# A change to a kernel

A Trainium2 kernel in raw Bass. Each change is traced through the code before it is run; then its result is given, and at the end why.

## The inputs

The reference program's inputs, by name, type and shape:

~~~text
x: float32 [6250, 256]
src: int32 [106250]
dst: int32 [106250]
edge_attr_128: float32 [106250, 128]
edge_weight1: float32 [106250, 1]
node_vec1: float32 [6250, 1]
node_vec1_n2: float32 [6250, 1]
L0_gnn_W1: float32 [256, 512]
L0_gnn_b1: float32 [512]
L0_gnn_g1: float32 [512]
L0_gnn_bt1: float32 [512]
L0_gnn_W2: float32 [512, 256]
L0_gnn_b2: float32 [256]
L0_gnn_g2: float32 [256]
L0_gnn_bt2: float32 [256]
L0_gnn_eps_gin: float32 []
L1_gnn_Wq: float32 [256, 256]
L1_gnn_bq: float32 [256]
L1_gnn_Wk: float32 [256, 256]
L1_gnn_bk: float32 [256]
L1_gnn_Wv: float32 [256, 256]
L1_gnn_bv: float32 [256]
L1_gnn_Wo: float32 [256, 256]
L1_gnn_bo: float32 [256]
L2_gnn_z_in: float32 [512, 256]
L2_gnn_z_out: float32 [512, 256]
L2_gnn_W_cent: float32 [1, 256]
L2_gnn_b_cent: float32 [256]
L2_gnn_W_vor: float32 [1, 256]
L2_gnn_b_vor: float32 [256]
L2_gnn_W_sum: float32 [128, 256]
L2_gnn_b_sum: float32 [256]
L3_gnn_W_in: float32 [256, 256]
L3_gnn_b_in: float32 [256]
L3_gnn_W_out: float32 [256, 256]
L3_gnn_b_out: float32 [256]
L3_gnn_W_ih: float32 [768, 512]
L3_gnn_b_ih: float32 [768]
L3_gnn_W_hh: float32 [768, 256]
L3_gnn_b_hh: float32 [768]
~~~

## The kernel

This version passes the check below. Parts that the changes do not touch are left out, as marked.

~~~python
import numpy as np
import concourse.bass as bass
from concourse import mybir
from contextlib import ExitStack
F32 = mybir.dt.float32
BF16 = mybir.dt.bfloat16
I32 = mybir.dt.int32
ALU = mybir.AluOpType
ACT = mybir.ActivationFunctionType
AX = mybir.AxisListType
P = 128
N, D, E, EA = 6250, 256, 106250, 128
HID = 2 * D
HEADS, HD = 8, 32
SCALE = 1.0 / float(np.sqrt(HD))
EPS = 1e-5
NW = -(-N // P)
NPAD = NW * P
TAIL = N - (NW - 1) * P
NC = -(-E // P) + 1
U = 16
IT = -(-(NC - 1 + NW - 1) // U)
STEPS = IT * U
ROWS = -(-STEPS // P) * P
RT = ROWS // P
HALF = U // 2
QUAD = 4
BEHIND = 8
AW = D + HEADS
GROUPS = P // HEADS
GS = STEPS // GROUPS
SCAN = GS * P
PAD_DST = 1 << 20
BIG = 1e30
LOW = -1e37
PLACES = 4
BANKS = 4
BANK = 512
NODE_BITS = 63
STEP_BITS = 1023
HERE = NODE_BITS - 1
KEY = 2.0 ** 110
OCT = 8
OCTS = NC // OCT
BIN_OCTS = STEPS // OCT
EW = EA + 1
ER = EA + 2
FIRST_OCTS = 18
# ... lines 49 to 55 stand in the diff
DEGMAX = 511
assert (NW - 1 - 4) % 4 == 0
assert NW <= NODE_BITS and STEPS + 1 <= STEP_BITS
assert NC % OCT == 0 and STEPS % OCT == 0 and OCTS % 2 == 0
assert NC % U == 0 and NODE_BITS % U == U - 1
assert STEPS % GROUPS == 0 and STEPS >= NC - 1 + NW - 1 + 0
class Kit:
    pass
def sbuf(nc, ctx, name, shape, dt=F32):
    return ctx.enter_context(nc.sbuf_tensor(name, shape, dt))
class Arena:
    def __init__(self, region):
        self.region, self.at = region, 0
    def take(self, shape, dt=F32):
        words = int(np.prod(shape[1:])) * (2 if dt == BF16 else 4)
        words = -(-words // 4)
        part = self.region[0:shape[0], self.at:self.at + words]
        self.at += words
        assert self.at <= self.region.shape[1], (self.at, self.region.shape)
        if dt != F32:
            part = part.bitcast(dt)
        if len(shape) == 3:
            part = part.rearrange("p (a b) -> p a b", a=shape[1])
        if len(shape) == 4:
            part = part.rearrange("p (a b c) -> p a b c", a=shape[1], b=shape[2])
        return part
def psum(nc, ctx, name, shape, dt=F32):
    return ctx.enter_context(nc.psum_tensor(name, shape, dt))
def sems(nc, k, *names):
    new = [nc.alloc_semaphore(n) for n in names]
    k.stage_sems += new
    return new
def end_stage(nc, k):
    nc.clear_and_free_semaphores(k.stage_sems)
    k.stage_sems = []
    nc.all_engine_barrier()
def load_steps(nc, engine, row, it):
    return nc.values_load_multi_w_load_instructions(
        row[0:1, bass.ds(it * U, U)], engines=[engine.engine], min_val=1, max_val=NW,
        skip_runtime_bounds_check_because="the tables hold one more than a block of nodes")[1]
def load_ends(nc, engine, ends):
    groups = [nc.values_load_multi_w_load_instructions(
# ... lines 98 to 101 left out
def load_lasts(nc, engine, row, group):
    return nc.values_load_multi_w_load_instructions(
        row[0:1, bass.ds(group * U, U)], engines=[engine.engine], min_val=2, max_val=STEPS + 1,
        skip_runtime_bounds_check_because="the row holds two more than a number of a step")[1]
def relay_chunk(nc, sp, lasts, row, c, s_row, row0, s_here, s_sum, s_used):
    sp.wait_ge(s_row[c % U], row0 + 16 * (c // U + 1))
    sp.sem_inc(s_here, 1)
# ... lines 109 to 111 left out
def relay_used(nc, sp, lasts, row, c, s_sum, s_used):
# ... lines 113 to 115 left out
    sp.sem_inc(s_used, 1)
# ... lines 117 to 121 left out
def bank_of(block, width):
    return bass.ds((block % BANKS) * BANK, width)
def clear_banks(pe, k, sums, zeros, s_sum, s_free):
    for b in range(BANKS):
        pe.matmul(sums[:, b * BANK:(b + 1) * BANK], zeros[:, 0:P], zeros[:, :], start=True, stop=True)
    pe.sem_inc(s_free, BANKS)
    pe.sem_inc(s_sum, 1)
def push(pe, k, spare):
    ones = k.ones.bitcast(BF16)
    pe.matmul(spare, ones[:, 0:1], ones[:, 0:1], start=True, stop=True)
def take_banks(act, k, ends, sums, width, place, s_sum, s_taken, s_free, turn=0):
    for w in range(NW):
        at = (w + 1 + turn) % BANKS * BANK
        act.wait_ge(s_sum, (ends[w] & STEP_BITS) + turn * STEPS)
        act.copy(place(w), sums[:, at:at + width]).then_inc(s_taken, 1)
        act.wait_ge(s_taken, turn * NW + w + 1)
        act.copy(sums[:, at:at + width], k.zero[:, 0:1].to_broadcast([P, width])).then_inc(s_free, 1)
def compare(dve, k, out, rows, columns):
    if rows is None:
        rows = k.iota_row[:, :].unsqueeze(1).to_broadcast([P, QUAD, P])
    return dve.tensor_tensor(out, rows, columns.unsqueeze(2).to_broadcast([P, QUAD, P]), ALU.is_equal)
def step_tables(nc, k, dst_rows, src_rows, x_rows):
    with ExitStack() as ctx:
        room = Arena(k.big[:, :])
# ... lines 146 to 171 left out
        (s_last, s_x, s_const, s_ident, s_lastf, s_lastb, s_count, s_ended, s_wps, s_chunk, s_gat, s_rel, s_rows,
         s_turn, s_tab, s_dve, s_place, s_lasts) = sems(
# ... lines 174 to 193 left out
        def _(pool):
            iota = lambda out, pattern, base, mult: pool.iota(
                out, pattern, base=base, channel_multiplier=mult, allow_small_or_imprecise_dtypes=True)
            pool.memset(k.ident[:, :], 0.0).then_inc(s_ident, 1)
            pool.memset(k.ones[:, :], 1.0).then_inc(s_const, 1)
# ... lines 199 to 212 left out
            pool.affine_select(out=k.above[:, :], in_=k.ones[:, :], compare_op=ALU.is_gt, fill=0.0, base=0,
                               pattern=[[1, P]], channel_multiplier=-1).then_inc(s_const, 1)
            pool.wait_ge(s_chunk, 1)
            for t in range(RT):
                for table, rows in ((dst_i, dst_rows), (src_i, src_rows)):
                    pool.indirect_dma_start(table[:, t, :], None, rows,
                                            bass.IndirectOffsetOnAxis(ap=chunk_i[:, t:t + 1], axis=0)).then_inc(s_gat, 16)
            pool.wait_ge(s_gat, 32 * RT)
        @block.tensor
        def _(pe):
            pe.wait_ge(s_const, 10)
            pe.wait_ge(s_lastf, 1)
            for h in range(2):
                pe.matmul(last_ps[:, h, 0:HB], k.ones[0:1, 0:NW - 1], last_f[:, h * HB:(h + 1) * HB],
                          start=True, stop=True).then_inc(s_lastb, 1)
            pe.wait_ge(s_ended, 1)
            for h in range(2):
                pe.matmul(wrow_ps[:, h, 0:HR], k.ones[0:NW - 1, 0:1], ended[:, h * HR:(h + 1) * HR],
                          start=True, stop=True).then_inc(s_wps, 1)
            for t in range(RT):
                pe.matmul(wcol_ps[:, t:t + 1], ended[:, t * P:(t + 1) * P], k.ones[0:NW - 1, 0:1],
                          start=True, stop=True).then_inc(s_wps, 1)
            for h in range(2):
                pe.matmul(last_ps[0:1, h, 0:HB], k.ones[0:NW - 1, 0:1], ahead[:, h * HB:(h + 1) * HB],
# ... lines 237 to 239 left out
            for t in range(RT):
                for n, rows in enumerate((dst_f, src_f)):
# ... lines 242 to 246 left out
        def _(dve):
# ... lines 248 to 265 left out
            dve.tensor_scalar(base_col[:, :], win_col[:, :], float(P), None, ALU.mult).then_inc(s_dve, 1)
            dve.tensor_tensor(chunk_f[:, :], step_col[:, :], win_col[:, :], ALU.subtract).then_inc(s_dve, 1)
# ... lines 268 to 270 left out
            for h in range(2):
                half = slice(h * HB, (h + 1) * HB)
                dve.scalar_tensor_tensor(out=k.lasts[:, half], in0=step_no[0:1, half], scalar=float(NW + 1),
                                         in1=last_ps[0:1, h, 0:HB], op0=ALU.add, op1=ALU.subtract).then_inc(s_lasts, 1)
            dve.wait_ge(s_gat, 32 * RT)
            for t in range(RT):
                dve.tensor_scalar(dst_f[:, t, :], dst_i[:, t, :], base_col[:, t:t + 1], None,
                                  ALU.subtract).then_inc(s_rel, 1)
# ... lines 279 to 284 left out
                dve.tensor_scalar(key_f[:, t, :], key_f[:, t, :], base_col[:, t:t + 1], KEY,
                                  ALU.add, ALU.mult).then_inc(s_rel, 1)
# ... lines 287 to 292 left out
def bin_positions(nc, k, ctx, room):
    hot = room.take([P, 2, OCT, NW], BF16)
    above = room.take([P, P], BF16)
    ones = room.take([P, 2], BF16)
# ... lines 297 to 300 left out
    room = k.binning
# ... lines 302 to 313 left out
    spread = [psum(nc, ctx, f"bp_spread{i}", [P, 512]) for i in range(2)]
    s_fill, s_filled, s_key, s_hot, s_counted, s_line, s_start, s_wins, s_spread, s_taken, s_row, s_wide = sems(
# ... lines 316 to 326 left out
    def tensor(pe):
        pe.wait_ge(s_key, 2)
        def count_bins(g):
            pe.wait_ge(s_hot, g + 1)
            for j in range(OCT):
                c = g * OCT + j
                ins = pe.matmul(counts[0:NW, c * 2 // NC, c % (NC // 2):c % (NC // 2) + 1], hot[:, g % 2, j, :],
                                ones[:, 0:1], start=True, stop=True)
            ins.then_inc(s_counted, 1)
        def first_chunks():
            pe.wait_ge(s_line, 5)
            pe.matmul(spread[0][0:NW, 0:1], k.above[0:NW, 0:NW], chunks, start=True, stop=True).then_inc(s_start, 1)
# ... lines 339 to 366 left out
    def vector(dve):
# ... lines 368 to 388 left out
        def widen(g):
            if g >= 2:
                dve.wait_ge(s_spread, g - 1)
            dve.tensor_tensor(wide[:, g % 2, :, :], k.ident[0:NW, 0:NW].unsqueeze(1).to_broadcast([NW, OCT, NW]),
                              base[:, g * OCT:(g + 1) * OCT].unsqueeze(2).to_broadcast([NW, OCT, NW]),
                              ALU.mult).then_inc(s_wide, 1)
# ... lines 395 to 440 left out
    def finish(dve):
        dve.wait_ge(s_taken, 2 * OCTS)
        at = k.place
        part = bin_i
# ... lines 445 to 455 left out
def first_gather(nc, k, table):
    width = D + 1
    with ExitStack() as ctx:
        room = Arena(k.side)
# ... lines 460 to 480 left out
        def _(sp):
            sp.sem_inc(s_here, HERE)
# ... lines 483 to 527 left out
def node_window(w):
    return bass.ds(w * D, D)
def sum_window(w, width=D):
    return bass.ds(w * AW, width)
def over_windows(engine, *stages, slots=2):
    lead = -(-(slots + max(lag for _, lag in stages)) // PLACES) * PLACES
    def place(n):
        for function, lag in stages:
            if 0 <= n - lag < NW:
                function(n - lag, (n - lag) % slots, TAIL if n - lag == NW - 1 else P)
    for n in range(lead):
        place(n)
    for turn in range(0, (NW - 1 - lead) // PLACES):
        for part in range(PLACES):
            for function, lag in stages:
                function(turn * PLACES + (lead + part - lag), (part - lag) % slots, P)
    for n in range(NW - 1, NW + max(lag for _, lag in stages)):
        place(n)
def early(w, n):
    return isinstance(w, int) and w < n
def row_moments(dve, k, x, stats, chain, base):
    dve.bn_stats(stats[:, 0:6], x).then_inc(chain, 1)
    dve.wait_ge(chain, base + 1)
    dve.sem_inc(k.s_hold, 1)
    return dve.bn_aggr(stats[:, 6:8], stats[:, 0:6])
def gin_mlp(nc, k, a):
    with ExitStack() as ctx:
# ... lines 555 to 561 left out
        room = Arena(fixed.region[:, fixed.at:])
# ... lines 563 to 577 left out
        s_w, s_eps, s_z, s_zps, s_zt, s_t, s_stat, s_kept, s_norm1, s_root = sems(
            nc, k, *(f"gina_{n}" for n in ("w", "eps", "z", "zps", "zt", "t", "stat", "kept", "norm1", "root")))
        s_w2, s_act1, s_x, s_u, s_usum, s_usq, s_tot, s_row, s_bc, s_all, s_tick = sems(
            nc, k, *(f"ginb_{n}" for n in ("w", "act1", "x", "u", "usum", "usq", "tot", "row", "bc", "all", "tick")))
        s_line, s_gate, s_lines, s_cols = sems(nc, k, *(f"ng_{n}" for n in ("line", "gate", "lines", "cols")))
        s_sent = sems(nc, k, *(f"ng_sent{n}" for n in range(GATE_SETS)))
        with nc.Block() as block:
            @block.sync
            def _(sp):
                sp.dma_start(w1[:, :, :], a["L0_gnn_W1"].rearrange("(c p) m -> p c m", p=P)).then_inc(s_w, 16)
                sp.dma_start(eps1[:, :], a["L0_gnn_eps_gin"].to_broadcast([P, 1])).then_inc(s_w, 16)
                for n, name in enumerate(("W_cent", "b_cent", "W_vor", "b_vor")):
                    sp.dma_start(lines[:, n, :], a[f"L2_gnn_{name}"].to_broadcast([P, D])).then_inc(s_lines, 16)
                sp.dma_start(nodes_in[:, 0, :], a["node_vec1_n2"]).then_inc(s_lines, 16)
                sp.dma_start(nodes_in[:, 1, :], a["node_vec1"]).then_inc(s_lines, 16)
                load_oct(sp, k, 0)
                for n, name in enumerate(("L0_gnn_b1", "L0_gnn_g1", "L0_gnn_bt1")):
                    sp.dma_start(cols[:, n, :], a[name].rearrange("o (c p) -> p (o c)", p=P),
                                 allow_slow_non_contiguous=True).then_inc(s_cols, 16)
                def send(w, slot, nodes):
                    at = w % GATE_SETS
                    sp.wait_ge(s_gate, w + 1)
                    sp.dma_start(k.node_gates[w * P:(w + 1) * P, :], gates[:, 2 * at:2 * at + 2, :].rearrange(
                        "p n d -> p (n d)")).then_inc(s_sent[at], 16)
                def stage(w, slot, nodes):
                    if w == 0 or (w < NW - 1 and 3 * w // OCT != (3 * w - 3) // OCT):
                        load_oct(sp, k, 3 * w // OCT + 1)
                over_windows(sp, (send, 0), (stage, 0))
# ... lines 606 to 608 left out
            def _(pool):
                for g in range(FIRST_OCTS):
                    spread_oct(pool, k, g)
            @block.vector
            def _(dve):
                dve.tensor_copy(k.count_in[:, :], k.acc.rearrange("p (w d) -> p w d", d=AW)[:, :, D])
                dve.wait_ge(s_w, 32)
                dve.tensor_scalar(eps1[:, :], eps1[:, :], 1.0, None, ALU.add).then_inc(s_eps, 1)
                dve.wait_ge(s_eps, 1)
                def combine(w, slot, nodes):
                    if not early(w, 2):
                        dve.wait_ge(s_zps, w - 1)
                    dve.scalar_tensor_tensor(out=z[:, slot, :], in0=x[:, node_window(w)], scalar=eps1[:, 0:1],
                                             in1=k.acc[:, sum_window(w)], op0=ALU.mult, op1=ALU.add).then_inc(s_z, 1)
                def measure(w, slot, nodes):
                    dve.wait_ge(s_kept, 2 * w + 2)
                    for m in range(4):
                        here = halves(w)[m // 2][:, m % 2 * P:m % 2 * P + nodes]
                        ins = dve.bn_stats(stats[:, m, bass.ds(w * 6, 6)], here)
                    ins.then_inc(s_stat, 1)
                def line(w, slot, nodes):
                    if early(w, 1):
                        dve.wait_ge(s_lines, 16 * 6)
                    at = w % GATE_SETS
                    if w >= GATE_SETS:
                        dve.wait_ge(s_sent[at], 16 * (w // GATE_SETS))
                    for n in range(2):
                        dve.scalar_tensor_tensor(out=gates[:, at * 2 + n, :], in0=lines[:, 2 * n, :],
                                                 scalar=nodes_in[:, n, bass.ds(w, 1)], in1=lines[:, 2 * n + 1, :],
                                                 op0=ALU.mult, op1=ALU.add).then_inc(s_line, 1)
                over_windows(dve, (combine, 0), (measure, 2), (line, 1))
# ... lines 640 to 644 left out
                dve.wait_ge(s_root, 1)
# ... lines 646 to 648 left out
                dve.tensor_tensor(scale1[:, :], scale1[:, :], cols[:, 1, :], ALU.mult).then_inc(s_norm1, 1)
                dve.tensor_tensor(shift1[:, :], cols[:, 0, :], mean1[:, :], ALU.subtract).then_inc(s_norm1, 1)
                dve.wait_ge(s_norm1, 8)
                dve.tensor_tensor(shift1[:, :], shift1[:, :], scale1[:, :], ALU.mult).then_inc(s_norm1, 1)
# ... lines 653 to 655 left out
            def _(pe):
                def turn(w, slot, nodes):
                    pe.wait_ge(s_z, w + 1)
                    if not early(w, 2):
                        pe.wait_ge(s_zt, w - 1)
                    for c in range(2):
                        ins = pe.transpose(zps[slot][:, c * P:(c + 1) * P], z[:, slot, c * P:(c + 1) * P], k.ident[:, :])
                    ins.then_inc(s_zps, 1)
                def hidden(w, slot, nodes):
                    pe.wait_ge(s_zt, w + 1)
                    if not early(w, 2):
                        pe.wait_ge(s_kept, 2 * w - 2)
                    for m in range(4):
                        for c in range(2):
                            ins = pe.matmul(tps[slot][:, m * P:(m + 1) * P], w1[:, c, m * P:(m + 1) * P],
                                            zt[:, slot, c * P:(c + 1) * P], start=(c == 0), stop=(c == 1))
                    ins.then_inc(s_t, 1)
                pe.wait_ge(s_w, 32)
                over_windows(pe, (turn, 0), (hidden, 1))
            @block.scalar
            def _(act):
                def gate(w, slot, nodes):
                    act.wait_ge(s_line, w * 2 + 2)
                    here = gates[:, w % GATE_SETS * 2:w % GATE_SETS * 2 + 2, :]
                    act.activation(here, here, ACT.Sigmoid).then_inc(s_gate, 1)
                def copy_turned(w, slot, nodes):
                    act.wait_ge(s_zps, w + 1)
                    if not early(w, 2):
                        act.wait_ge(s_t, w - 1)
                    act.copy(zt[:, slot, :], zps[slot][:, 0:D]).then_inc(s_zt, 1)
                def keep(w, slot, nodes):
                    act.wait_ge(s_t, w + 1)
                    for h, here in enumerate(halves(w)):
                        act.copy(here, tps[slot][:, h * D:(h + 1) * D]).then_inc(s_kept, 1)
                over_windows(act, (keep, 2), (copy_turned, 0), (gate, 2))
                act.wait_ge(s_norm1, 4)
                act.activation(root1[:, :], moments[:, :, 1], ACT.Sqrt, bias=k.eps[:, 0:1]).then_inc(s_root, 1)
        room = Arena(fixed.region[:, fixed.at:])
# ... lines 694 to 698 left out
        part = room.take([P, 2, D])
# ... lines 700 to 702 left out
        with nc.Block() as block:
            @block.sync
            def _(sp):
                sp.dma_start(w2[:, :, :], a["L0_gnn_W2"].rearrange("(c p) m -> p c m", p=P)).then_inc(s_w2, 16)
                sp.dma_start(b2[:, :], a["L0_gnn_b2"].to_broadcast([P, D])).then_inc(s_w2, 16)
                sp.dma_start(g2[:, :], a["L0_gnn_g2"]).then_inc(s_w2, 16)
                sp.dma_start(bt2[:, :], a["L0_gnn_bt2"]).then_inc(s_w2, 16)
                for q in range(FIRST_OCTS + 1, MLP_OCTS + 2):
                    load_oct(sp, k, q)
            @block.gpsimd
            def _(pool):
                def spread(w, slot, nodes):
                    if w < 4 * SECOND_OCTS:
                        pool.wait_ge(s_act1, w + 1)
                        spread_part(pool, k, FIRST_OCTS + w // 4, w % 4 * 2, 2)
                over_windows(pool, (spread, 0))
            @block.vector
            def _(dve):
                dve.memset(total, 0.0).then_inc(s_tot, 2)
                dve.wait_ge(s_w2, 16 * 4)
                def close(w, slot, nodes):
                    dve.wait_ge(s_x, w + 1)
                    dve.tensor_tensor(part[:, slot, :], ups[slot][:, 0:D], x[:, node_window(w)], ALU.add).then_inc(s_u, 1)
                    dve.wait_ge(s_u, w + 1)
                    dve.tensor_tensor(k.acc[:, sum_window(w)], part[:, slot, :], b2[:, :], ALU.add).then_inc(s_usum, 1)
                def square(w, slot, nodes):
                    dve.wait_ge(s_usum, w + 1)
                    if not early(w, 2):
                        dve.wait_ge(s_tot, w * 2)
                    dve.sem_inc(s_tick, 1)
                    dve.tensor_tensor(squares[:, slot, :], k.acc[:, sum_window(w)], k.acc[:, sum_window(w)],
                                      ALU.mult).then_inc(s_usq, 1)
                def column_sums(w, slot, nodes):
                    dve.wait_ge(s_usq, w + 1)
                    dve.wait_ge(s_tot, w * 2 + 2)
                    dve.tensor_tensor(total[0:nodes, 0, :], total[0:nodes, 0, :], k.acc[0:nodes, sum_window(w)],
# ... lines 739 to 741 left out
                over_windows(dve, (close, 2), (square, 3), (column_sums, 4))
                mean, var, scale, shift = (row[:, n, :] for n in range(4))
                dve.wait_ge(s_all, 1)
                dve.tensor_scalar(mean, tot_ps[:, 0:D], 1.0 / N, None, ALU.mult).then_inc(s_row, 1)
                dve.wait_ge(s_row, 1)
                dve.tensor_tensor(scale, mean, mean, ALU.mult).then_inc(s_row, 1)
                dve.wait_ge(s_row, 2)
                dve.scalar_tensor_tensor(out=var, in0=tot_ps[:, D:2 * D], scalar=1.0 / N, in1=scale, op0=ALU.mult,
                                         op1=ALU.subtract).then_inc(s_row, 1)
                dve.wait_ge(s_row, 3)
                dve.tensor_scalar(var, var, 0.0, None, ALU.max).then_inc(s_row, 1)
                dve.wait_ge(s_root, 2)
                dve.reciprocal(var, shift).then_inc(s_row, 1)
                dve.wait_ge(s_row, 5)
                dve.tensor_tensor(scale, var, g2[:, :], ALU.mult).then_inc(s_row, 1)
                dve.wait_ge(s_row, 6)
                dve.tensor_tensor(mean, mean, scale, ALU.mult).then_inc(s_row, 1)
                dve.wait_ge(s_row, 7)
                dve.tensor_tensor(shift, bt2[:, :], mean, ALU.subtract).then_inc(s_row, 1)
                dve.wait_ge(s_bc, 1)
                dve.tensor_copy(k.norm2, bc_ps[:, :])
            @block.scalar
            def _(act):
                def activate(w, slot, nodes):
                    if not early(w, 2):
                        act.wait_ge(s_x, w - 1)
                    for m in range(4):
                        here = halves(w)[m // 2][:, m % 2 * P:(m % 2 + 1) * P]
                        ins = act.activation(act1[:, slot, m * P:(m + 1) * P], here, ACT.Relu, bias=shift1[:, m:m + 1],
                                             scale=scale1[:, m:m + 1])
                    ins.then_inc(s_act1, 1)
                over_windows(act, (activate, 0))
                act.wait_ge(s_row, 4)
                act.activation(row[:, 3, :], row[:, 1, :], ACT.Sqrt, bias=k.eps[0:1, 0:1]).then_inc(s_root, 1)
            @block.tensor
            def _(pe):
                pe.wait_ge(s_w2, 16 * 4)
                def product(w, slot, nodes):
                    pe.wait_ge(s_act1, w + 1)
                    if not early(w, 2):
                        pe.wait_ge(s_u, w - 1)
                    for m in range(4):
                        ins = pe.matmul(ups[slot][:, 0:D], act1[:, slot, m * P:(m + 1) * P], w2[:, m, :],
                                        start=(m == 0), stop=(m == 3))
                    ins.then_inc(s_x, 1)
                over_windows(pe, (product, 1))
                pe.wait_ge(s_tot, 2 * NW + 2)
                pe.matmul(tot_ps[:, :], k.ones[:, 0:1], total.rearrange("p a d -> p (a d)"), start=True, stop=True).then_inc(s_all, 1)
                pe.wait_ge(s_row, 8)
                pe.matmul(bc_ps[:, :], k.ones[0:1, :], row[:, 2:4, :].rearrange("o a d -> o (a d)"),
                          start=True, stop=True).then_inc(s_bc, 1)
def gin_close_and_project(nc, k, a):
    with ExitStack() as ctx:
# ... lines 795 to 835 stand in the diff
                dve.scalar_tensor_tensor(out=here, in0=here, scalar=0.0, in1=x[:, node_window(w)], op0=ALU.max,
                                         op1=ALU.add).then_inc(s_res, 1)
            def measure(w, slot, nodes):
                dve.wait_ge(s_res, w * 2 + 1)
                row_moments(dve, k, part[:, slot, :], stats[:, slot * 9:slot * 9 + 9], s_res, w * 2 + 1).then_inc(s_mom, 1)
            def scale(w, slot, nodes):
                st = stats[:, slot * 9:slot * 9 + 9]
                dve.wait_ge(s_root, w + 1)
                dve.reciprocal(st[:, 8:9], st[:, 8:9]).then_inc(s_inv, 1)
                dve.wait_ge(s_inv, w + 1)
                dve.wait_ge(s_zps, w + 1)
# ... lines 847 to 878 stand in the diff
                for c in range(2):
                    ins = pe.transpose(zps[slot][:, c * P:(c + 1) * P], new[:, slot, c * P:(c + 1) * P], k.ident[:, :])
                ins.then_inc(s_zps, 1)
            def project(w, slot, nodes):
                pe.wait_ge(s_zt, w + 3)
                if isinstance(w, int) and w < 2:
# ... lines 885 to 895 stand in the diff
        @block.scalar
        def _(act):
            act.sem_inc(s_zt, 2)
            act.sem_inc(s_kept, 2)
            def keep(w, slot, nodes):
                act.wait_ge(s_new, w + 3)
                act.copy(x[:, node_window(w)], new[:, slot, :]).then_inc(s_kept, 1)
                act.wait_ge(s_zps, w + 3)
                act.wait_ge(s_qkv, w + 1)
                act.copy(turned[:, slot, :], zps[slot][:, 0:D]).then_inc(s_zt, 1)
            def root(w, slot, nodes):
# ... lines 907 to 913 stand in the diff
        ring = room.take([P, U, 2 * D])
        onehot = room.take([P, HALF, P])
        places = room.take([1, 2, U * P], BF16)
        one_row = room.take([1, P], BF16)
        prod = room.take([P, 2, D])
        query = k.big[:, NW * AW - D:NW * AW + NW * D]
        qps = [psum(nc, ctx, f"es_q{i}", [P, 512]) for i in range(4)]
        pps = [psum(nc, ctx, f"es_p{i}", [P, QUAD * P]) for i in range(2)]
        s_one, s_wide, s_hot, s_q, s_prod, s_sim, s_stored = sems(
            nc, k, *(f"es_{n}" for n in ("one", "wide", "hot", "q", "prod", "sim", "stored")))
        s_places = sems(nc, k, "es_places0", "es_places1")
        s_vout = sems(nc, k, *(f"es_vout{u}" for u in range(U)))
        s_row, row0 = k.s_row, k.rows_before
        k.rows_before += 16 * IT
        block = ctx.enter_context(nc.Block())
        @block.gpsimd
        def _(pool):
            for s in range(STEPS):
                u = s % U
                if u % QUAD == 0:
                    pool.wait_ge(s_prod, s + QUAD)
                    pool.wait_ge(s_stored, s + QUAD)
                pool.indirect_dma_start(ring[:, u, :], None, k.kv_rows, bass.IndirectOffsetOnAxis(
                    ap=k.idx[:, s:s + 1], axis=0)).then_inc(s_row[u], 16)
        @block.sync
        def _(sp):
            sp.sem_inc(s_stored, U)
            LAG = 4
            def stored(it, u):
                sp.wait_ge(s_vout[u], it * 16 + 16)
                sp.sem_inc(s_stored, 1)
            for it in range(0, IT):
                for u in range(U):
                    sp.wait_ge(s_row[u], it * 16 + (row0 + 16))
                    sp.dma_start(k.v_edge[bass.ds(it * U * P + u * P, P), :], ring[:, u, D:]).then_inc(s_vout[u], 16)
                    if u >= LAG:
                        stored(it, u - LAG)
                for u in range(U - LAG, U):
                    stored(it, u)
        @block.scalar
        def _(act):
            for it in range(0, IT):
# ... lines 956 to 960 left out
        def _(pe):
            def widen(q):
                it, part = q // (U // QUAD), q % (U // QUAD)
                pe.wait_ge(s_places[it % 2], 16 * (it // 2 + 1))
                if q >= 2:
                    pe.wait_ge(s_hot, (q - 1) * QUAD)
                pe.matmul(pps[q % 2][:, :], one_row, places[:, it % 2, part * QUAD * P:(part + 1) * QUAD * P],
                          start=True, stop=True).then_inc(s_wide, 1)
            pe.wait_ge(s_one, 1)
            pe.sem_inc(s_q, 4)
            widen(0)
            widen(1)
            for it in range(0, IT):
                block_at = load_steps(nc, pe, k.win, it)
                for u in range(U):
                    s = it * U + u
                    if u % QUAD == 0:
                        pe.wait_ge(s_hot, s + QUAD)
                        if s // QUAD + 2 < STEPS // QUAD:
                            widen(s // QUAD + 2)
                    pe.wait_ge(s_prod, it * U + (U + u + 1 - 4))
                    pe.matmul(qps[u % 4][:, 0:D], onehot[:, u % HALF, :], query[:, bass.ds(block_at[u] * D, D)],
                              start=True, stop=True).then_inc(s_q, 1)
        @block.vector
        def _(dve):
            def hot(q):
# ... lines 987 to 989 left out
                at = q * QUAD % HALF
                dve.tensor_scalar(onehot[:, at:at + QUAD, :].rearrange("p s e -> p (s e)"), pps[q % 2][:, :],
                                  k.iota_col[:, 0:1], None, ALU.is_equal).then_inc(s_hot, QUAD)
            def score(it, u):
# ... lines 994 to 996 left out
                dve.tensor_tensor(prod[:, u % 2, :], qps[u % 4][:, 0:D], ring[:, u, 0:D], ALU.mult).then_inc(s_prod, 1)
            def heads(it, u):
                dve.wait_ge(s_prod, it * U + (U + u + 1))
                at = (it * U + u) * HEADS
                dve.tensor_reduce(k.sims[:, at:at + HEADS], prod[:, u % 2, :].rearrange("p (h d) -> p h d", h=HEADS), AX.X,
                                  ALU.add).then_inc(s_sim, 1)
            dve.sem_inc(s_prod, U)
            dve.sem_inc(s_sim, 2)
# ... lines 1005 to 1014 left out
def load_oct(engine, k, g):
    if g >= 2:
        engine.wait_ge(k.s_spread[g % 2], 16 * OCT * (g // 2))
    engine.dma_start(k.staging[:, g % 2, :, :].rearrange("p r d -> p (r d)"),
                     k.edge_rows[:, g * OCT * ER:(g + 1) * OCT * ER]).then_inc(k.s_staged[g % 2], 16)
def spread_oct(pool, k, g):
    spread_part(pool, k, g, 0, OCT)
def spread_part(pool, k, g, first, count):
    if first == 0:
        pool.wait_ge(k.s_staged[g % 2], 16 * (g // 2 + 1))
    for j in range(first, first + count):
        c = g * OCT + j
        pool.indirect_dma_start(k.bin_rows, bass.IndirectOffsetOnAxis(ap=k.place[:, c:c + 1], axis=0),
                                k.staging[:, g % 2, j, :], None).then_inc(k.s_spread[g % 2], 16)
def softmax_weights(nc, k):
    T = 5
    STEPS_OF_SCAN = (9, 17)
    with ExitStack() as ctx:
        room = Arena(k.big[:, :])
# ... lines 1034 to 1036 left out
        three = room.take([P, SCAN])
# ... lines 1038 to 1048 left out
        s_key, s_mask, s_stage, s_turn, s_in, s_c, s_edge, s_row, s_col, s_back, s_bturn, s_out = sems(
# ... lines 1050 to 1053 left out
        def keys(offset, columns):
            run = flat[P + offset:P + offset + GROUPS * SCAN].rearrange("(g o t) -> g o t", g=GROUPS, o=1)[:, :, columns]
            return run.to_broadcast([GROUPS, HEADS, columns.stop - columns.start])
        block = ctx.enter_context(nc.Block())
        @block.gpsimd
        def _(pool):
            for g in range(PROJECT_OCTS, EARLY_OCTS):
                spread_oct(pool, k, g)
        @block.sync
        def _(sp):
# ... lines 1064 to 1066 left out
            for g in range(PROJECT_OCTS + 1, EARLY_OCTS + 2):
                load_oct(sp, k, g)
        @block.scalar
        def _(act):
            act.sem_inc(s_stage, T)
            act.wait_ge(s_mask, 4)
            for it in range(0, GS // T):
                for u in range(T):
                    act.wait_ge(s_turn, it * T + (u + 1))
                    act.copy(stage[:, u, :].rearrange("p (g h) -> p g h", g=GROUPS),
                             sims[:, bass.ds(it * T + u, 1), :, :].rearrange("p j g h -> p (j g) h")).then_inc(s_stage, 1)
            act.wait_ge(s_c, STEPS_OF_SCAN[1])
            for it in range(0, GS // T):
                for u in range(T):
                    act.wait_ge(s_turn, it * T + (GS + u + 1))
                    act.copy(stage[:, u, :], three[:, bass.ds(it * T * P + u * P, P)]).then_inc(s_stage, 1)
            act.wait_ge(s_out, GS + T)
            act.activation(k.sims, k.sims, ACT.Exp, scale=SCALE).then_inc(s_back, 1)
        @block.tensor
        def _(pe):
            pe.sem_inc(s_turn, T)
            def turn(base):
                for it in range(0, GS // T):
                    for u in range(T):
                        pe.wait_ge(s_stage, it * T + (base + T + u + 1))
                        pe.wait_ge(s_in if base == 0 else s_out, it * T + (u + 1))
                        pe.transpose(tps[u][:, :], stage[:, u, :], k.ident[:, :]).then_inc(s_turn, 1)
            def edges(n):
# ... lines 1095 to 1098 left out
                pe.matmul(cps[:, n:n + 1], row_in[:, :], k.ones[0:1, 0:1], start=True, stop=True).then_inc(s_row, 1)
# ... lines 1100 to 1104 left out
        def _(dve):
# ... lines 1106 to 1111 left out
            dve.tensor_scalar(neg[:, :], neg[:, :], -BIG, None, ALU.mult).then_inc(s_mask, 1)
# ... lines 1113 to 1116 left out
            dve.sem_inc(s_in, T)
            for it in range(0, GS // T):
                for u in range(T):
                    dve.wait_ge(s_turn, it * T + (T + u + 1))
                    dve.tensor_scalar(three[:, bass.ds(it * T * P + u * P, P)], tps[u][:, :], 1.0, None,
                                      ALU.mult).then_inc(s_in, 1)
            done = [0]
            c = lambda: dve.wait_ge(s_c, done[0])
            def next_c(ins):
                ins.then_inc(s_c, 1)
# ... lines 1127 to 1152 left out
            dve.tensor_tensor(edge[:, 0, 1:2], key[:, 0:1], key[:, SCAN:SCAN + 1], ALU.subtract).then_inc(s_edge, 1)
            dve.tensor_tensor(edge[:, 1, 1:2], key[:, 1:2], key[:, SCAN + 1:SCAN + 2], ALU.subtract).then_inc(s_edge, 1)
# ... lines 1155 to 1162 left out
            dve.sem_inc(s_out, T)
            for it in range(0, GS // T):
                for u in range(T):
                    here = sims[:, bass.ds(it * T + u, 1), :, :].rearrange("p j g h -> p (j g) h")
                    dve.wait_ge(s_turn, it * T + (GS + T + u + 1))
                    dve.tensor_tensor(here, here, tps[u][:, :].rearrange("p (g h) -> p g h", g=GROUPS),
                                      ALU.subtract).then_inc(s_out, 1)
def weighted_sums(nc, k):
    with ExitStack() as ctx:
        room = Arena(k.side)
# ... lines 1173 to 1178 left out
        s_zeros, s_hot, s_weight, s_side, s_sum, s_taken, s_free = sems(
            nc, k, *(f"ws_{n}" for n in ("zeros", "hot", "weight", "side", "sum", "taken", "free")))
        s_v = sems(nc, k, *(f"ws_v{q}" for q in range(U // 2)))
        s_loaded = sems(nc, k, *(f"ws_loaded{n}" for n in range(WS_SLOTS)))
        s_sorted = sems(nc, k, *(f"ws_sorted{n}" for n in range(WS_SLOTS)))
# ... lines 1184 to 1268 left out
def attend_first(nc, k, a, ctx):
    SETS = 4
    AHEAD = 2
    room = Arena(k.side[:, NW * EW:NW * D - 4 * NW])
# ... lines 1273 to 1282 left out
    s_w, s_bo, s_share, s_index, s_agg, s_turn, s_turned, s_out, s_part, s_biased, s_summed, s_both = sems(nc, k, *(
# ... lines 1284 to 1294 left out
    def pool(pool):
        def add_bias(w):
            here = x[:, node_window(w)]
            pool.tensor_tensor(here, here, bo[:, :], ALU.add).then_inc(s_biased, 1)
        def add_gates(w):
            here, both = k.acc[:, sum_window(w)], gates[:, w % SETS, 0, :]
# ... lines 1301 to 1319 left out
    def tensor(pe):
        pe.wait_ge(s_w, 16)
        def step(s):
            w = block_at(s, TURN_AT)
            if w is not None:
# ... lines 1325 to 1327 left out
                for c in range(2):
                    ins = pe.transpose(tps[w % 2][:, c * P:(c + 1) * P], agg[:, w % 2, c * P:(c + 1) * P], k.ident[:, :])
                ins.then_inc(s_turn, 1)
            w = block_at(s, PROJECT_AT)
            if w is not None:
# ... lines 1333 to 1336 left out
                for c in range(2):
                    ins = pe.matmul(out, agg_t[:, w % 2, c * P:(c + 1) * P], wo[:, c, :], start=(c == 0), stop=(c == 1))
# ... lines 1339 to 1379 left out
def attr_sums(nc, k, a):
    RING = 4
    LEAD = 2 * QUAD
    with ExitStack() as ctx:
        room = Arena(k.sims)
# ... lines 1385 to 1392 left out
        acc = k.attr_acc.rearrange("p w d -> p (w d)")
# ... lines 1394 to 1460 left out
def attend_close(nc, k, a):
    S = 4
    with ExitStack() as ctx:
        room = Arena(k.sims)
# ... lines 1465 to 1477 left out
        part = sets.take([P, S, D])
# ... lines 1479 to 1481 left out
        s_w, s_first, s_root1, s_two, s_stats, s_mom2, s_root2, s_inv2, s_shift2, s_new, s_sent = sems(
# ... lines 1483 to 1499 left out
        def _(pool):
# ... lines 1501 to 1506 left out
            def add_fetched(w, slot, nodes):
                here = z[:, slot, :]
# ... lines 1509 to 1529 left out
        def _(act):
# ... lines 1531 to 1533 left out
            def twice(w, slot, nodes):
                if not early(w, S):
                    act.wait_ge(s_new, w - (S - 1))
                act.activation(part[:, slot, :], x[:, node_window(w)], ACT.Identity, bias=shift1[:, w:w + 1],
                               scale=scale1[:, w:w + 1]).then_inc(s_two, 1)
# ... lines 1539 to 1543 left out
            def second_root(w, slot, nodes):
                act.wait_ge(s_mom2, w + 1)
                act.activation(scale2[:, slot:slot + 1], moments2[:, slot, 1:2], ACT.Sqrt,
                               bias=k.eps[:, 0:1]).then_inc(s_root2, 1)
            def close(w, slot, nodes):
                act.wait_ge(s_shift2, w + 1)
                act.activation(x[:, node_window(w)], part[:, slot, :], ACT.Identity, bias=shift2[:, slot:slot + 1],
                               scale=scale2[:, slot:slot + 1]).then_inc(s_new, 1)
            over(act, (close, 4), (copy_turned, 0), (second_root, 3), (twice, 0))
        @block.vector
        def _(dve):
# ... lines 1555 to 1564 left out
            def count(w, slot, nodes):
                here = k.acc[:, sum_window(w)]
                dve.scalar_tensor_tensor(out=here, in0=b_sum, scalar=k.count_out[:, w:w + 1], in1=here, op0=ALU.mult,
                                         op1=ALU.add).then_inc(s_count, 1)
            def add_terms(w, slot, nodes):
                here = part[:, slot, :]
# ... lines 1571 to 1573 left out
            def measure(w, slot, nodes):
# ... lines 1575 to 1596 left out
    room = Arena(k.sims)
# ... lines 1598 to 1603 left out
def fold_weights(nc, k, a, gps):
    w = k.gate
    room = Arena(k.X.rearrange("p w d -> p (w d)"))
# ... lines 1607 to 1610 left out
    s_w, s_wide, s_mm, s_read, s_share = sems(nc, k, "fw_w", "fw_wide", "fw_mm", "fw_read", "fw_share")
# ... lines 1612 to 1621 left out
    def tensor(pe):
        def step(t):
# ... lines 1624 to 1626 left out
            way, part = jobs[n]
# ... lines 1628 to 1635 left out
            ins = pe.matmul(gps[h][:, 0:hi - lo], left, w_ih[:, way * 2 + c, lo:hi], start=(c == 0), stop=(c == 1))
# ... lines 1637 to 1639 left out
    def vector(dve):
        def step(t):
# ... lines 1642 to 1654 left out
            if 0 <= n < len(jobs) and part_of in (3, 5):
                way, part = jobs[n]
# ... lines 1657 to 1665 left out
def gate_parts(nc, k, ctx, room):
# ... lines 1667 to 1669 left out
    turned = room.take([P, 4 * P])
    gates = room.take([P, 4 * D])
    bias = room.take([P, 4 * D])
# ... lines 1673 to 1675 left out
    s_b, s_bias, s_rows, s_turn, s_turned, s_mm, s_gate, s_out = sems(
# ... lines 1677 to 1730 left out
    def tensor(pe):
        def step(it, u):
            if u == 4:
# ... lines 1734 to 1737 left out
                for n in range(4):
                    left = rows if n < 2 else state[:, it % 2, :]
                    ins = pe.transpose(tps[:, n * P:(n + 1) * P], left[:, n % 2 * P:(n % 2 + 1) * P], k.ident[:, :])
                ins.then_inc(s_turn, 1)
            if 6 <= u < 14:
# ... lines 1743 to 1749 left out
                if bank == 0:
                    ins = pe.matmul(gps[0][:, :], left, right[:, 0:2 * D], start=(c == 0), stop=(c == 3))
                else:
                    at = 0 if c < 2 else D
                    ins = pe.matmul(gps[1][:, at:at + D], left, right[:, 2 * D:], start=(c % 2 == 0), stop=(c % 2 == 1))
# ... lines 1755 to 1759 left out
def last_gathers(nc, k, a):
    with ExitStack() as ctx:
        room = Arena(k.side)
# ... lines 1763 to 1810 left out
        def _(pe):
# ... lines 1812 to 1815 left out
            for t in range(2 * STEPS):
# ... lines 1817 to 1823 left out
                at = u * D if turn else slot_of(t, node[u], D)
# ... lines 1825 to 1851 left out
def gru_close(nc, k, a):
    w = k.gate
    S = 4
    GROUP = 4
    with ExitStack() as ctx:
        room = Arena(k.side)
# ... lines 1858 to 1861 left out
        part = room.take([P, S, D])
# ... lines 1863 to 1865 left out
        root = room.take([P, NW])
# ... lines 1867 to 1870 left out
        s_mean, s_turn, s_turned, s_mm, s_gate, s_cand, s_tanh, s_new, s_mom, s_kept, s_root, s_inv, s_done, \
            s_out, s_both, s_reset, s_mixed, s_full = sems(nc, k, *(f"gr_{n}" for n in (
# ... lines 1873 to 1895 left out
        def _(pe):
            def turn(w_, slot, nodes):
# ... lines 1898 to 1900 left out
                for c in range(2):
                    ins = pe.transpose(tps[slot % 2][:, c * P:(c + 1) * P], mean[:, slot, c * P:(c + 1) * P], k.ident[:, :])
                ins.then_inc(s_turn, 1)
            def products(w_, slot, nodes):
                pe.wait_ge(s_turned, w_ + 1)
                for lo, hi, used in ((0, 2 * D, s_both), (2 * D, H3, s_cand)):
# ... lines 1907 to 1909 left out
                    for c in range(2):
                        ins = pe.matmul(out, mean_t[:, slot, c * P:(c + 1) * P], w.ways[:, 2 + c, lo:hi], start=(c == 0),
# ... lines 1912 to 1915 left out
        def _(act):
            def means(w_, slot, nodes):
# ... lines 1918 to 1920 left out
                act.activation(mean[:, slot, :], outward[:, node_window(w_)], ACT.Copy,
                               scale=w.share[:, 1, bass.ds(w_, 1)]).then_inc(s_mean, 1)
# ... lines 1923 to 1937 left out
        def _(pool):
# ... lines 1939 to 1942 left out
            def mix(w_, slot, nodes):
                here = part[:, slot, :]
# ... lines 1945 to 1987 left out
def build(nc, k, a):
    with ExitStack() as ctx:
# ... lines 1990 to 1994 left out
        k.kv_rows = dram("kv_rows", [NPAD, 2 * D]).ap()
# ... lines 1996 to 2005 left out
        k.acc = k.big[:, 0:NW * AW]
        k.side = k.big[:, NW * AW:NW * AW + NW * D]
# ... lines 2008 to 2011 left out
        k.norm2 = k.sims[:, 0:2 * D]
# ... lines 2013 to 2028 left out
        k.ones = sbuf(nc, ctx, "ones", [P, P])
# ... lines 2030 to 2038 left out
        k.s_row = [nc.alloc_semaphore(f"s_row{u}") for u in range(U)]
        k.gate_bias = (a["L3_gnn_b_ih"], a["L3_gnn_b_hh"])
        k.s_z = [nc.alloc_semaphore(f"s_z{i}") for i in range(4)]
# ... lines 2042 to 2108 left out
~~~

## The check

Each version is built for the chip and then run in the instruction-level simulator with its race detector on. The run must end, and the outputs must be finite and agree with the reference within bounds. A version can fail by a data race, a semaphore race, a deadlock, NaN or inf, wrong values, a read of memory that it has not written, or a refusal by the build. The simulator fills memory that was never written with NaN and refuses most reads of bytes that still belong to an earlier tile.

## Change 1, to the kernel above

~~~diff
--- before.py
+++ after.py
@@ -49,7 +49,9 @@
 SECOND_OCTS = 12
 MLP_OCTS = FIRST_OCTS + SECOND_OCTS
 GATE_SETS = 4
-PROJECT_OCTS = MLP_OCTS + (NW - 1) // OCT
+THIRD_OCTS = 16
+PROJECT_OCTS = MLP_OCTS + THIRD_OCTS
+KV_SETS = 4
 EARLY_OCTS = PROJECT_OCTS + 3
 WS_PACE = 12
 WS_SLOTS = 6
@@ -795,41 +797,64 @@
         room = Arena(k.sims[:, 2 * D:])
         wq = room.take([P, 2, D])
         wkv = room.take([P, 2, 2 * D])
-        bias = room.take([P, 3 * D])
+        three = room.take([3, 3 * D], BF16)
+        ones = room.take([3, P], BF16)
+        scratch = Arena(room.region[0:1, room.at:])
+        rest = scratch.take([1, 4 * D])[:, 0:3 * D]
+        bias = scratch.take([1, 3 * D])
+        parts = scratch.take([1, 3, 3 * D], BF16)
         new = room.take([P, 2, D])
         turned = room.take([P, 2, D])
-        kv = room.take([P, 2, 2 * D])
+        kv = room.take([P, KV_SETS, 2 * D])
         part = room.take([P, 2, D])
         stats = room.take([P, 2 * 9])
         zps = [psum(nc, ctx, f"qkv_z{i}", [P, 512]) for i in range(2)]
         qps = [psum(nc, ctx, f"qkv_q{i}", [P, 512]) for i in range(2)]
         kps = [psum(nc, ctx, f"qkv_k{i}", [P, 512]) for i in range(2)]
         x = k.X.rearrange("p w d -> p (w d)")
-        s_w, s_part, s_res, s_mom, s_root, s_inv, s_new, s_kept, s_zps, s_zt, s_qkv, s_kv, s_tick = sems(
+        s_w, s_part, s_res, s_mom, s_root, s_inv, s_new, s_kept, s_zps, s_zt, s_qkv, s_kv, s_b, s_split, s_three = sems(
             nc, k, *(f"qkv_{n}" for n in ("w", "part", "res", "mom", "root", "inv", "new", "kept", "zps", "zt", "qkv",
-                                          "kv", "tick")))
-        s_out = sems(nc, k, "qkv_out0", "qkv_out1")
+                                          "kv", "b", "split", "three")))
+        s_out = sems(nc, k, *(f"qkv_out{n}" for n in range(KV_SETS)))
         block = ctx.enter_context(nc.Block())
         @block.sync
         def _(sp):
+            for n, name in enumerate(("L1_gnn_bq", "L1_gnn_bk", "L1_gnn_bv")):
+                sp.dma_start(bias[:, n * D:(n + 1) * D], a[name]).then_inc(s_b, 16)
             sp.dma_start(wq[:, :, :], a["wq_t"].rearrange("(c p) m -> p c m", p=P)).then_inc(s_w, 16)
             sp.dma_start(wkv[:, :, 0:D], a["wk_t"].rearrange("(c p) m -> p c m", p=P)).then_inc(s_w, 16)
             sp.dma_start(wkv[:, :, D:], a["wv_t"].rearrange("(c p) m -> p c m", p=P)).then_inc(s_w, 16)
-            for n, name in enumerate(("L1_gnn_bq", "L1_gnn_bk", "L1_gnn_bv")):
-                sp.dma_start(bias[:, n * D:(n + 1) * D], a[name].to_broadcast([P, D])).then_inc(s_w, 16)
+            sp.wait_ge(s_split, 6)
+            sp.dma_start(three, parts.rearrange("o n d -> (o n) d")).then_inc(s_three, 16)
             def send(w, slot, nodes):
                 sp.wait_ge(s_kv, w + 1)
-                sp.dma_start(k.kv_rows[bass.ds(w * P, P), :], kv[:, slot, :]).then_inc(s_out[slot], 16)
+                sp.dma_start(k.kv_rows[bass.ds(w * P, P), :], kv[:, w % KV_SETS, :]).then_inc(s_out[w % KV_SETS], 16)
             def stage(w, slot, nodes):
-                if w % OCT == 0 and 0 < w < NW - 1:
-                    load_oct(sp, k, MLP_OCTS + 1 + w // OCT)
+                if w % 3 == 1 and 4 <= w < NW - 1:
+                    load_oct(sp, k, MLP_OCTS + 1 + w // 3)
             over_windows(sp, (send, 0), (stage, 0))
-            sp.wait_ge(s_out[0], 16 * (NW + 1) // 2)
-            sp.wait_ge(s_out[1], 16 * (NW // 2))
+            for n in range(KV_SETS):
+                sp.wait_ge(s_out[n], 16 * len(range(n, NW, KV_SETS)))
         @block.vector
         def _(dve):
             dve.sem_inc(s_new, 2)
-            dve.wait_ge(s_w, 16 * 6)
+            dve.tensor_copy(ones, k.ones[0:3, :]).then_inc(s_split, 1)
+            dve.wait_ge(s_b, 48)
+            dve.tensor_copy(parts[:, 0, :], bias).then_inc(s_split, 1)
+            dve.wait_ge(s_split, 2)
+            dve.tensor_tensor(rest, bias, parts[:, 0, :], ALU.subtract).then_inc(s_split, 1)
+            dve.wait_ge(s_split, 3)
+            dve.tensor_copy(parts[:, 1, :], rest).then_inc(s_split, 1)
+            dve.wait_ge(s_split, 4)
+            dve.tensor_tensor(bias, rest, parts[:, 1, :], ALU.subtract).then_inc(s_split, 1)
+            dve.wait_ge(s_split, 5)
+            dve.tensor_copy(parts[:, 2, :], bias).then_inc(s_split, 1)
+            def widen(w, slot, nodes):
+                dve.tensor_tensor(part[:, slot, :], k.acc[:, sum_window(w)], k.norm2[:, 0:D], ALU.mult).then_inc(s_part, 1)
+            def shift(w, slot, nodes):
+                here = part[:, slot, :]
+                dve.wait_ge(s_part, w * 2 + 1)
+                dve.tensor_tensor(here, here, k.norm2[:, D:2 * D], ALU.add).then_inc(s_part, 1)
             def residual(w, slot, nodes):
                 here = part[:, slot, :]
                 dve.wait_ge(s_part, w * 2 + 2)
@@ -847,32 +872,18 @@
                 dve.wait_ge(s_kept, w + 1)
                 dve.tensor_scalar(new[:, slot, :], part[:, slot, :], st[:, 6:7], st[:, 8:9], ALU.subtract,
                                   ALU.mult).then_inc(s_new, 1)
-            def bias_q(w, slot, nodes):
-                dve.wait_ge(s_qkv, w + 3)
-                dve.tensor_tensor(k.side[:, node_window(w)], qps[slot][:, 0:D], bias[:, 0:D], ALU.add)
-            def bias_kv(w, slot, nodes):
-                if not early(w, 2):
-                    dve.wait_ge(s_out[slot], (w - slot) * 8)
-                dve.tensor_tensor(kv[:, slot, :], kps[slot][:, :], bias[:, D:], ALU.add).then_inc(s_kv, 1)
-            over_windows(dve, (scale, 2), (residual, 1), (bias_q, 5), (measure, 1), (bias_kv, 5))
+            over_windows(dve, (scale, 2), (widen, 0), (residual, 1), (shift, 0), (measure, 1))
         @block.gpsimd
         def _(pool):
-            def norm(w, slot, nodes):
-                here = part[:, slot, :]
-                pool.wait_ge(s_new, w + 1)
-                pool.sem_inc(s_tick, 1)
-                pool.tensor_tensor(here, k.acc[:, sum_window(w)], k.norm2[:, 0:D], ALU.mult).then_inc(s_part, 1)
-                pool.wait_ge(s_part, w * 2 + 1)
-                pool.tensor_tensor(here, here, k.norm2[:, D:2 * D], ALU.add).then_inc(s_part, 1)
-            def spread(w, slot, nodes):
-                if w < NW - 1:
-                    spread_part(pool, k, MLP_OCTS + w // OCT, w % OCT, 1)
-            over_windows(pool, (norm, 0), (spread, 0))
+            for g in range(MLP_OCTS, PROJECT_OCTS):
+                spread_oct(pool, k, g)
         @block.tensor
         def _(pe):
             pe.sem_inc(s_zps, 2)
             pe.sem_inc(s_qkv, 2)
-            pe.wait_ge(s_w, 16 * 6)
+            pe.wait_ge(s_w, 16 * 3)
+            pe.wait_ge(s_three, 16)
+            pe.wait_ge(s_split, 1)
             def turn(w, slot, nodes):
                 pe.wait_ge(s_new, w + 3)
                 pe.wait_ge(s_zt, w + 1)
@@ -885,11 +896,13 @@
                     pass
                 else:
                     pe.wait_ge(s_kv, w - 1)
+                pe.matmul(qps[slot][:, 0:D], ones, three[:, 0:D], start=True, stop=False)
                 for c in range(2):
-                    pe.matmul(qps[slot][:, 0:D], turned[:, slot, c * P:(c + 1) * P], wq[:, c, :], start=(c == 0),
+                    pe.matmul(qps[slot][:, 0:D], turned[:, slot, c * P:(c + 1) * P], wq[:, c, :], start=False,
                               stop=(c == 1))
+                pe.matmul(kps[slot][:, :], ones, three[:, D:], start=True, stop=False)
                 for c in range(2):
-                    ins = pe.matmul(kps[slot][:, :], turned[:, slot, c * P:(c + 1) * P], wkv[:, c, :], start=(c == 0),
+                    ins = pe.matmul(kps[slot][:, :], turned[:, slot, c * P:(c + 1) * P], wkv[:, c, :], start=False,
                                     stop=(c == 1))
                 ins.then_inc(s_qkv, 1)
             over_windows(pe, (turn, 3), (project, 4))
@@ -907,7 +920,14 @@
                 act.wait_ge(s_mom, w + 1)
                 st = stats[:, slot * 9:slot * 9 + 9]
                 act.activation(st[:, 8:9], st[:, 7:8], ACT.Sqrt, bias=k.eps[:, 0:1]).then_inc(s_root, 1)
-            over_windows(act, (keep, 3), (root, 1))
+            def keep_q(w, slot, nodes):
+                act.wait_ge(s_qkv, w + 3)
+                act.copy(k.side[:, node_window(w)], qps[slot][:, 0:D])
+            def keep_kv(w, slot, nodes):
+                if w >= KV_SETS:
+                    act.wait_ge(s_out[w % KV_SETS], 16 * (w // KV_SETS))
+                act.copy(kv[:, w % KV_SETS, :], kps[slot][:, :]).then_inc(s_kv, 1)
+            over_windows(act, (keep, 3), (keep_q, 5), (keep_kv, 5), (root, 1))
 def edge_scores(nc, k):
     with ExitStack() as ctx:
         room = Arena(k.acc)
~~~

### Trace

1. Hunks in order.
   - Constants: `THIRD_OCTS = 16`, `PROJECT_OCTS` rises, `KV_SETS = 4`, and `EARLY_OCTS` follows.
   - Buffers: `bias` [P, 768] goes. `three` and `ones` (BF16) are added, and a one-partition scratch (`rest`, `bias`, `parts`) shares bytes with the later `new`, `turned`, `kv`. `kv` gets four slots.
   - Semaphores: `s_tick` goes; `s_b`, `s_split`, `s_three` come; there are four `s_out`.
   - Sync: bias rows load to one partition, a DMA spreads `parts` to three partitions, sends use `w % KV_SETS`, and octet loads run every third window.
   - Vector: the bias is split into three BF16 parts. `widen` and `shift` replace the pool's `norm`, and the bias additions go.
   - Pool: only whole-octet spreads remain.
   - Tensor: a bias matmul opens each group in `qps` and `kps`.
   - Scalar: `keep_q` and `keep_kv` evacuate PSUM.

2. Octets. NW = 49, NC = 832, OCTS = 104, STEPS = 880. MLP_OCTS = 30, PROJECT_OCTS goes from 36 to 46, EARLY_OCTS from 39 to 49. Earlier loads end at 31 (`range(FIRST_OCTS + 1, MLP_OCTS + 2)`). The new stage fires at w = 4, 7, ..., 46 and loads 31 + w//3 = 32 to 46. Softmax continues at 47. Each octet is loaded once, and the parity of EARLY_OCTS is unchanged.

3. Can sync and pool block each other? Load 32 waits for `s_spread[0]` at 128 * 16, which is octet 30 spread; octet 30 was loaded in the MLP stage. Load 46 needs 23 even octets, 0 to 44. Pool waits only on staged loads. No increments of the same parity overlap, since octet g+2 cannot spread before its load. This closes. Users of EARLY_OCTS in `weighted_sums` are left out.

4. Space. In words: 512 + 1024 + 384 + 64 + 512 + 512 + 2048 + 512 + 18 = 5586. Sims for 880 steps by 8 heads are 7040 columns, 6528 after `norm2`, if its row has that size. Scratch needs 1024 + 768 + 1152 = 2944 from offset 1984, which also fits.

5. Does scratch sharing race? `rest` covers `new` and part of `turned`. It is last read by the fifth split op, and vector waits `s_split` 5 before going on to `scale`. `bias` and `parts` lie over `kv`. The first `keep_kv` comes behind `keep_q`'s wait for `s_qkv`, raised by a project that follows `pe.wait_ge(s_three, 16)`, and that DMA waited `s_split` 6. Closed.

6. Split values. Three BF16 parts with subtraction of each carry the fp32 bias. `s_split` is raised by vector alone, 1 to 6, and each dependent op waits. `s_b` 48 is all three DMAs. `ones` is written before count 1, which tensor waits for.

7. The spreading DMA: `parts.rearrange("o n d -> (o n) d")` folds a size-1 partition dim with a free dim. The Trainium skill's DMA page says a DMA takes the partition from dim 0 and applies later steps inside that row. If the folded dim kept a 768-element step as dim 0, the addressing would be doubtful. Bass's handling of the size-1 fold is not printed, so this stays a risk and not a finding.

8. PSUM. Each `start=True` bias matmul covers `qps[:, 0:D]` or all of `kps`, in separate one-bank tensors, and later matmuls use `start=False`. Project w waits `s_kv` at w - 1, meaning `keep_kv(w-2)`; `keep_q(w-2)` precedes it on scalar's FIFO. The operands are 3 rows at partition 0, both BF16. Closed.

9. Waits on scalar. At n it runs keep(n-3), keep_q(n-5), keep_kv(n-5), root(n-1). For n = 5: keep(2) needs project(0) and scale(2), which needs root(2), issued at n = 3. keep_q(0) then needs project(0), which needs keep(0), issued at n = 3. No cycle. At w = 4 `keep_kv` waits `s_out[0]` 16; at w = 48 it waits 192. Final waits are 13 and 12, 12, 12 sends, sum 49. Closed.

10. Vector loop, n = 1: widen(1), residual(0) waits `s_part` 2, shift(1) waits 3, measure(0). n = 2: scale(0), widen(2), residual(1) waits 4, shift(2) waits 5. Counts fit, and read-after-write is covered.

11. What did the removed `norm` wait for? `pool.wait_ge(s_new, w + 1)`: with the initial 2, that is scale(w-2) complete, before overwriting `part[:, slot, :]`. The new `widen` carries no wait. At n = 2, scale(0) ends with `tensor_scalar(new[:, slot, :], part[:, slot, :], ...)` reading slot 0, and the next instruction is widen(2) writing slot 0. Does any wait lie between? scale's waits (`s_root`, `s_inv`, `s_zps`, `s_kept`) all precede that read. No.

12. Can program order on one queue stand for it? The Trainium skill's Vector page speaks of a pipeline flush that holds the next op's start, but adds that an op which is not held starts earlier, and says the DRAIN does not make a read-after-write safe. It does not state that a write after a read needs no semaphore. Elsewhere the code waits for just this pattern. `take_banks` copies out of `sums`, waits its own `s_taken`, then overwrites on the same scalar queue. `twice` waits `s_new` from `close`, issued on that same engine just before, prior to rewriting `part`. That suggests the detector wants completion.

13. Are the other reuses on vector ordered? measure(2) rewrites the statistics that scale(0) reads. residual(2) waits for shift(2), a later vector op on a FIFO queue, so those are behind a wait. Only scale(n-2) to widen(n) stays bare, for n from 2 to 48.

14. Weighing. Loads, PSUM groups, scratch and slots hold. The first fault is the bare overwrite of `part` by `widen` at window 2, directly behind `scale`'s read, with the removed `s_new` wait having been its order. It is on every schedule, provided the detector counts same-engine overwrites. The DMA fold in step 7 is second. A data race is forecast, with real room for a pass if queue order is accepted.

Verdict before the run: it fails with a data race (chance of passing: 42 in 100).

### Result

The version was refused by the build.

~~~text
AssertionError: Cannot rearrange SBTensorHandle or PSumTensorHandle across different partitions
  line 2127, in kernel: build(nc, Kit(), handles)
  line 2070, in build: gin_close_and_project(nc, k, a)
  line 820, in gin_close_and_project: @block.sync
  line 828, in _: sp.dma_start(three, parts.rearrange("o n d -> (o n) d")).then_inc(s_three, 16)
~~~

## Trying a fix

Step 7 names the line, 828: `(o n) d` folds free dim 3 of `parts` into its partition dim 1, which Bass refuses. A repair must move each part by its own DMA and count 3 * 16 = 48. Step 11's unordered overwrite, unreached here, gets its `s_new` wait back.

~~~diff
--- before.py
+++ after.py
@@ -826,5 +826,6 @@
             sp.dma_start(wkv[:, :, D:], a["wv_t"].rearrange("(c p) m -> p c m", p=P)).then_inc(s_w, 16)
             sp.wait_ge(s_split, 6)
-            sp.dma_start(three, parts.rearrange("o n d -> (o n) d")).then_inc(s_three, 16)
+            for n in range(3):
+                sp.dma_start(three[n:n + 1, :], parts[:, n, :]).then_inc(s_three, 16)
             def send(w, slot, nodes):
                 sp.wait_ge(s_kv, w + 1)
@@ -851,4 +852,5 @@
             dve.tensor_copy(parts[:, 2, :], bias).then_inc(s_split, 1)
             def widen(w, slot, nodes):
+                dve.wait_ge(s_new, w + 1)
                 dve.tensor_tensor(part[:, slot, :], k.acc[:, sum_window(w)], k.norm2[:, 0:D], ALU.mult).then_inc(s_part, 1)
             def shift(w, slot, nodes):
@@ -883,5 +885,5 @@
             pe.sem_inc(s_qkv, 2)
             pe.wait_ge(s_w, 16 * 3)
-            pe.wait_ge(s_three, 16)
+            pe.wait_ge(s_three, 48)
             pe.wait_ge(s_split, 1)
             def turn(w, slot, nodes):
~~~

Each DMA now pairs one [1, 768] row with one [1, 768] row, and tensor waits for all three, so scratch reuse stays ordered. `s_new` starts at 2 and reaches w + 1 with scale(w-2), issued just before widen(w), so no cycle arises. Space is unchanged. What remains open is the left-out code that uses the raised `EARLY_OCTS`, and mixing BF16 and fp32 products in one PSUM group. A pass is likelier than not. Chance of passing: 77 in 100.

The patched version passed the check.

The run confirms that the build accepts three DMAs of one row each and that 48 is a count the tensor engine reaches; the patched version was not run on a chip. The patch cures the refusal with three DMAs in place of one. The try's "must" is too strong: the build bars the fold of the on-chip tensor, and the parts could also go by way of a DRAM tensor, since DRAM tensors are rearranged across such dims elsewhere, as in `a["wq_t"].rearrange("(c p) m -> p c m", p=P)`. The wait on `s_new` in `widen` restores the order that `norm` had; no run tested it alone.

## Why change 1 failed

The rule that decides comes from the message: the builder allows no rearrange of an on-chip handle that merges across the partition dim, even where that dim has size 1. The Trainium skill's SBUF page gives a related one: an operand's partitions come from dim 0 alone, and later dims are steps along the partition. Before the change, DMAs with `a[name].to_broadcast([P, D])` filled `bias` from DRAM, so no on-chip tensor was folded.

The trace in hindsight. Step 7 reached the right line and did not finish. It saw that a size-1 partition dim was merged with a free dim, then took the handling as unknown and called it "a risk and not a finding". The shape `[1, 3, 3 * D]`, the pattern `(o n)` and the rule that partitions come from dim 0 were all in hand. The printed code's other foldings of on-chip tensors, such as `"p n d -> p (n d)"` on `gates` and `"p r d -> p (r d)"` on `k.staging`, keep the partition dim by itself; the `"o a d -> o (a d)"` on `row` keeps even a size-1 one apart. Step 14 then ranked a possible race above it, though a build refusal comes before any run.

The bare overwrite of steps 11 and 12 was not tested, since the failing version was never built. The patched version does not have it: `widen` there begins with `dve.wait_ge(s_new, w + 1)`. Whether the detector would have objected without that wait is not shown by any run.

To carry over. When a change rearranges an SBUF or PSUM tensor, check that the `rearrange` keeps the partition dim by itself, a size-1 one included. A doubtful build-time operand should be weighed ahead of a run-time race.
